# A change to a kernel

A Trainium2 kernel in raw Bass. Each change is traced through the code before it is run; then its result is given, and at the end why.

## The inputs

The reference program's inputs, by name, type and shape:

~~~text
x: float32 [3125, 256]
src: int32 [50000]
dst: int32 [50000]
edge_type_2: int32 [50000]
edge_weight: float32 [50000]
L0_gnn_W_src: float32 [256, 256]
L0_gnn_W_dst: float32 [256, 256]
L0_gnn_att_src: float32 [2, 8, 32]
L0_gnn_att_dst: float32 [2, 8, 32]
L0_gnn_bias: float32 [256]
L0_gnn_ln1_g: float32 [256]
L0_gnn_ln1_b: float32 [256]
L0_gnn_ln2_g: float32 [256]
L0_gnn_ln2_b: float32 [256]
L0_gnn_ffn_W1: float32 [1024, 256]
L0_gnn_ffn_b1: float32 [1024]
L0_gnn_ffn_W2: float32 [256, 1024]
L0_gnn_ffn_b2: float32 [256]
L0_ffn_gate_w: float32 [256, 16]
L0_ffn_gate_b: float32 [16]
L0_ffn_w1: float32 [16, 256, 512]
L0_ffn_b1: float32 [16, 512]
L0_ffn_w2: float32 [16, 512, 256]
L0_ffn_b2: float32 [16, 256]
L0_ffn_gamma: float32 [256]
L0_ffn_beta: float32 [256]
~~~

## The kernel

This version passes the check below. Parts that the changes do not touch are left out, as marked.

~~~python
import concourse.bass as bass
from concourse import mybir
from contextlib import ExitStack
P = 128
N_NODES = 3125
BLOCKS = -(-N_NODES // P)
ROWS = BLOCKS * P
N_EDGES = 50000
EDGE_TILES = -(-N_EDGES // P)
NO_NODE = (BLOCKS + 1) * P
D = 256
KD = D // P
H, C = 8, 32
# ... lines 14 to 16 left out
EXPERTS, FE = 16, 512
KE = FE // P
EPS = 1e-5
LOT = P // H
LOTS = -(-(EDGE_TILES + BLOCKS) // LOT)
SLOTS = LOTS * LOT
SLOT_GROUPS = -(-SLOTS // P)
NEG = -3.0e38
ROW = D + 2 * H
SUMS = ROW + 1
ASSIGN = 2 * BLOCKS
# ... lines 28 to 35 stand in the diff
ARENA = 48500
fp32 = mybir.dt.float32
bf16 = mybir.dt.bfloat16
u32 = mybir.dt.uint32
i32 = mybir.dt.int32
ALU = mybir.AluOpType
ACT = mybir.ActivationFunctionType
AX = mybir.AxisListType.X
def take(eng, sem, n=1):
    eng.wait_ge(sem, n)
    eng.sem_inc(sem, -n)
class Chain:
    def __init__(self, eng, sem):
        self.eng, self.sem, self.n = eng, sem, 0
# ... lines 50 to 53 left out
    def also(self, ins):
        ins.then_inc(self.sem, 1)
        self.n += 1
    def close(self):
        self.eng.wait_ge(self.sem, self.n)
        self.eng.sem_inc(self.sem, -self.n)
        self.n = 0
def numbers(nc, eng, row, most):
    _, got = nc.values_load_multi_w_load_instructions(
        row, engines=[eng.engine], min_val=0, max_val=most,
        skip_runtime_bounds_check_because="the numbers are clamped on the chip when they are made")
    return got
def build(nc, a, out, scratch):
    ctx = ExitStack()
    with ctx:
        def sem(name):
            return ctx.enter_context(nc.semaphore(name))
        def sb(name, shape, dt=fp32):
            return ctx.enter_context(nc.sbuf_tensor(name, shape, dt))
        banks = [ctx.enter_context(nc.psum_tensor(f"bank{i}", [P, 512], fp32)) for i in range(8)]
        ident = sb("ident", [P, P])
        ones = sb("ones", [P, P])
        from_on = sb("from_on", [P, P])
        lane = sb("lane", [P, P])
        part = sb("part", [P, 1])
        heads = sb("heads", [P, KD, H])
        arena = sb("arena", [P, ARENA])
        def at(off, *dims, dt=fp32):
            n = 1
            for d in dims:
                n *= d
            assert off + n <= ARENA, (off, n)
            v = arena[:, off:off + n]
            if dt != fp32:
                v = v.bitcast(dt)
            if len(dims) == 2:
                v = v.rearrange("p (a b) -> p a b", b=dims[1])
            elif len(dims) == 3:
                v = v.rearrange("p (a b c) -> p a b c", b=dims[1], c=dims[2])
            return v
# ... lines 94 to 97 left out
        dtab = sb("dtab", [P, BLOCKS, 3 * H])
# ... lines 99 to 130 left out
        def stats_to_scales(v, link, st, mn, rs, t):
            link(v.tensor_tensor(mn, st[:, :, 1], st[:, :, 4], ALU.add))
            link(v.tensor_tensor(t, st[:, :, 1], st[:, :, 4], ALU.subtract))
# ... lines 134 to 138 left out
        src_at = sb("src_at", [P, SLOTS], u32)
        neglocal = sb("neglocal", [P, SLOTS])
        kind = sb("kind", [P, SLOTS])
        weight = sb("weight", [P, SLOTS])
        blk = sb("blk", [P, SLOTS], i32)
        dmask = sb("dmask", [P, LOT])
        hsel = sb("hsel", [P, H])
        hselT = sb("hselT", [H, P])
        lastrow_i = at(o, EDGE_TILES, dt=i32)[0:1, :]; o += EDGE_TILES
# ... lines 148 to 156 left out
        raw = [at(o + i * SLOT_GROUPS * P, SLOT_GROUPS, P, dt=dt) for i, dt in enumerate((i32, i32, i32, fp32))]
# ... lines 158 to 167 left out
        assert o <= WIDE_AT, o
# ... lines 169 to 179 left out
        with nc.Block() as block:
# ... lines 181 to 204 left out
            def _(g):
# ... lines 206 to 210 left out
                link(g.iota(lane[:, :], pattern=[[1, P]], base=0, channel_multiplier=0,
                            allow_small_or_imprecise_dtypes=True))
                link.also(g.iota(part[:, :], pattern=[[1, 1]], base=0, channel_multiplier=1,
                                 allow_small_or_imprecise_dtypes=True))
                link.also(g.affine_select(out=ident[:, :], in_=ident[:, :], compare_op=ALU.not_equal, fill=1.0,
                                          base=0, pattern=[[-1, P]], channel_multiplier=1))
                link.also(g.affine_select(out=from_on[:, :], in_=from_on[:, :], compare_op=ALU.is_ge, fill=0.0,
                                          base=0, pattern=[[-1, P]], channel_multiplier=1))
                link(g.affine_select(out=heads[:, :, :], in_=heads[:, :, :], compare_op=ALU.is_ge, fill=0.0,
                                     base=0, pattern=[[P, KD], [-C, H]], channel_multiplier=1))
                link(g.affine_select(out=heads[:, :, :], in_=heads[:, :, :], compare_op=ALU.is_ge, fill=0.0,
                                     base=C - 1, pattern=[[-P, KD], [C, H]], channel_multiplier=-1))
                link.close()
                g.sem_inc(s_const, 1)
                g.iota(tilerow, pattern=[[1, EDGE_TILES]], base=0, channel_multiplier=0,
                       allow_small_or_imprecise_dtypes=True).then_inc(s_iota, 1)
                g.wait_ge(s_iota, 1)
                g.iota(slot_no, pattern=[[P, SLOT_GROUPS]], base=0, channel_multiplier=1,
                       allow_small_or_imprecise_dtypes=True).then_inc(s_iota, 1)
                g.wait_ge(s_stile, 1)
                for i, name in enumerate(("src", "dst", "kind", "weight")):
                    for q in range(SLOT_GROUPS):
                        g.indirect_dma_start(out=raw[i][:, q, :], out_offset=None, in_=a[name],
                                             in_offset=bass.IndirectOffsetOnAxis(ap=slot_tile_i[:, q:q + 1], axis=0)
                                             ).then_inc(s_rec, 16)
            @block.vector
            def _(v):
# ... lines 238 to 247 left out
                def normalise(first, last, n):
                    v.wait_ge(s_std, n)
                    link(v.reciprocal(rstd[:, first:last], rstd[:, first:last]))
                    for b in range(first, last):
                        v.tensor_scalar(xb[:, b, :], xb[:, b, :], mean[:, b:b + 1], rstd[:, b:b + 1],
                                        ALU.subtract, ALU.mult).then_inc(s_ln, 1)
# ... lines 254 to 264 left out
                v.sem_inc(s_attm, 1)
# ... lines 266 to 270 left out
                link(v.tensor_scalar(slot_tile, slot_tile, float(EDGE_TILES - 1), None, ALU.min))
# ... lines 272 to 277 left out
                link.also(v.tensor_tensor(wv[:, :, ROW + H:], vec[:, :, 3 * H:], wv[:, :, ROW:ROW + H], ALU.subtract))
                link(v.tensor_tensor(by_head[:, :, :, C + 1], vec[:, :, H:2 * H], by_head[:, :, :, C], ALU.subtract))
                v.sem_inc(s_vc, 1)
                link(v.tensor_tensor(slot_blk, slot_no, slot_tile, ALU.subtract))
                link(v.tensor_scalar(slot_off, slot_blk, float(P), None, ALU.mult))
# ... lines 283 to 285 left out
                v.sem_inc(s_diag, 1)
# ... lines 287 to 289 left out
                link.also(v.tensor_copy(hselT[:, :].rearrange("p (s h) -> p s h", h=H), ident[0:H, 0:H].unsqueeze(1).to_broadcast([H, LOT, H])))
                link.also(v.tensor_copy(wide.rearrange("p m (s h) -> p (m s) h", h=H), ident[:, :].unsqueeze(2).to_broadcast([P, P, H])))
                v.wait_ge(s_bbc, 1)
                link.also(v.tensor_scalar(blk[:, :], banks[6][:, 0:SLOTS], float(BLOCKS - 1), None, ALU.min))
# ... lines 294 to 298 left out
                for q in range(SLOT_GROUPS):
                    link.also(v.tensor_scalar(rlocal[:, q, :], rdst[:, q, :], slot_off[:, q:q + 1], None, ALU.subtract))
                v.wait_ge(dve_step, link.n)
                link(v.tensor_scalar(rok, rlocal, 0.0, None, ALU.is_ge))
                link(v.scalar_tensor_tensor(out=rok, in0=rlocal, scalar=float(P), in1=rok, op0=ALU.is_lt, op1=ALU.mult))
# ... lines 304 to 307 left out
                v.sem_inc(s_rows, 1)
                for i, dst in enumerate((src_at, neglocal, kind, weight)):
                    v.wait_ge(s_rt, i + 1)
                    v.tensor_copy(dst[:, :], banks[6 + i % 2][:, 0:SLOTS]).then_inc(s_rtc, 1)
                v.wait_ge(s_pjc, BLOCKS)
                own = proj[:, :, 0:ROW].rearrange("p b (h c) -> p b h c", c=C + 2)[:, :, :, C]
                link.also(v.tensor_copy(dtab[:, :, 0:2 * H], proj[:, :, ROW:]))
                link(v.tensor_tensor(dtab[:, :, 2 * H:], own, proj[:, :, ROW:ROW + H], ALU.add))
                link(v.scalar_tensor_tensor(out=dtab[:, :, 2 * H:], in0=dtab[:, :, 2 * H:], scalar=0.2,
                                            in1=dtab[:, :, 2 * H:], op0=ALU.mult, op1=ALU.max))
                link.close()
# ... lines 319 to 412 left out
        assert o <= acc_at, o
# ... lines 414 to 416 left out
        ccut = at(o, 2 * SLOTS + 1)[0:H]; o += 2 * SLOTS + 1
# ... lines 418 to 420 left out
        cends = at(o, LOTS, LOT, 2); o += 2 * SLOTS
        ekey = at(o, 2 * SLOTS)[0:H]; o += 2 * SLOTS
        assert o <= WIDE_AT, o
# ... lines 424 to 429 left out
        assert o <= ARENA, o
        xln = at(2 * BLOCKS * D, BLOCKS, D)
        EARLY_GROUPS = 2
        assert (2 * BLOCKS + EARLY_GROUPS * GROUP) * D <= RING * LOT * SUMS
# ... lines 434 to 437 left out
        def spread(vec, n=BLOCKS):
            return vec.unsqueeze(1).to_broadcast([P, n, D])
# ... lines 440 to 472 left out
        with nc.Block() as block:
            @block.sync
            def _(sp):
                for n in range(LOTS):
# ... lines 477 to 479 left out
                    sp.dma_start(hotT[:, n % TURNED, :, :].rearrange("p s e -> p (s e)"),
                                 lot_rows.to_broadcast([P, LOT * P])).then_inc(s_turned[n % TURNED], 16)
                    if n == TURNED:
# ... lines 483 to 486 left out
                        for i in range(6):
                            sp.dma_start(vecs[:, i, :], a["vecs"][i:i + 1, :].to_broadcast([P, D])).then_inc(s_vec, 16)
# ... lines 489 to 493 left out
            def _(g):
                for n in range(LOTS):
                    for s in range(LOT):
                        if n >= RING and s % 4 == 0:
                            g.wait_ge(s_sum, (n - RING) * LOT + s + 4)
                        g.indirect_dma_start(out=xg[:, n % RING, s, 0:ROW], out_offset=None, in_=scratch["xs"],
                                             in_offset=bass.IndirectOffsetOnAxis(ap=src_at[:, n * LOT + s:n * LOT + s + 1], axis=0)
# ... lines 501 to 507 left out
            def _(v):
# ... lines 509 to 512 left out
                link.also(v.memset(ccut[:, 2 * SLOTS:], NEG))
                link.also(v.memset(xg[:, :, :, ROW:], 1.0))
                v.wait_ge(s_keyc, 8)
                v.tensor_tensor(cends, dmask[:, :].unsqueeze(1).unsqueeze(3).to_broadcast([P, LOTS, LOT, 2]),
                                tkey[:, :, 0:P:P - 1].unsqueeze(2).to_broadcast([P, LOTS, LOT, 2]), ALU.mult).then_inc(s_cend, 1)
# ... lines 518 to 521 left out
                link.also(v.tensor_copy(ekey[:, 512:], banks[5][0:H, 0:2 * SLOTS - 512]))
                link.also(v.tensor_scalar(dlane, banks[6][0:H, 0:LOTS], -1.0, None, ALU.mult))
                v.wait_ge(dve_step, link.n)
                link(v.tensor_tensor(ccut[:, 1:2 * SLOTS], ekey[:, 1:], ekey[:, 0:2 * SLOTS - 1], ALU.not_equal))
                link.also(v.tensor_scalar(ccut[:, 1:2 * SLOTS], ccut[:, 1:2 * SLOTS], NEG, None, ALU.mult))
                link.also(v.memset(acc, 0.0))
                v.wait_ge(dve_step, link.n)
                v.sem_inc(s_ready, 1)
                def adder(n):
                    into = numbers(nc, v, blk[0:1, n * LOT:(n + 1) * LOT], BLOCKS - 1)
                    def add(s):
# ... lines 533 to 536 left out
                        sums = acc[:, bass.ds(into[s], 1), :]
                        v.tensor_tensor(sums, sums, banks[2 + j % SUM_BANKS][:, 0:SUMS].unsqueeze(1), ALU.add).then_inc(s_add, 1)
                    return add
                def lot(n, add):
# ... lines 541 to 552 left out
                    link.also(v.tensor_tensor(typed, terms[:, :, :, 1], kind[:, slots].unsqueeze(2).to_broadcast([P, LOT, H]), ALU.mult))
# ... lines 554 to 570 left out
                    v.tensor_tensor(placed, dmask[:, :].unsqueeze(2).to_broadcast([P, LOT, 2]),
                                    ends[:, ::-1].unsqueeze(1).to_broadcast([P, LOT, 2]), ALU.mult).then_inc(s_ends, 1)
# ... lines 573 to 580 left out
                    if n:
# ... lines 582 to 585 left out
                        link.also(v.tensor_tensor(drop, before, carried, ALU.subtract))
                        add(12)
                        v.wait_ge(dve_step, link.n)
                        v.scalar_tensor_tensor(out=faded, in0=lane[0:H, :], scalar=dlane[:, n - 1:n], in1=drop.to_broadcast([H, P]),
                                               op0=ALU.is_equal, op1=ALU.mult).then_inc(s_faded, 1)
                        add(13)
                    v.wait_ge(s_cout, n + 1)
                    link.also(v.tensor_tensor(picked_in, banks[0][:, 2 * P:2 * P + 2 * LOT].rearrange("p (s e) -> p e s", e=2),
                                              dmask[:, :].unsqueeze(1).to_broadcast([P, 2, LOT]), ALU.mult))
# ... lines 595 to 602 left out
                    link.also(v.tensor_tensor(diff[:, :, :, 0], alpha, got, ALU.subtract))
                    v.tensor_tensor(diff[:, :, :, 1], own, got, ALU.subtract).then_inc(s_diff, 1)
                    if n:
                        v.wait_ge(s_fade, n)
                        v.wait_ge(s_add, n * LOT)
                        sums = acc[:, bass.ds(first_of[n], 1), 0:ROW].rearrange("p o (h c) -> p (o h) c", c=C + 2)
                        link.also(v.tensor_tensor(sums, sums, fade.unsqueeze(2).to_broadcast([P, H, C + 2]), ALU.mult))
                    v.wait_ge(s_exp, n + 1)
                    v.wait_ge(dve_step, link.n)
                    link(v.tensor_tensor(scaled, heads_of(r, 0, LOT)[:, :, :, C], weight[:, slots].unsqueeze(2).to_broadcast([P, LOT, H]), ALU.mult))
                    next_add = None
                    for q in range(QUADS):
                        rows = heads_of(r, 4 * q, 4 * q + 4)[:, :, :, 0:C]
                        v.tensor_tensor(rows, rows, scaled[:, 4 * q:4 * q + 4, :].unsqueeze(3).to_broadcast([P, 4, H, C]), ALU.mult).then_inc(s_row, 1)
                        if q == 1:
                            next_add = adder(n)
                            if n + 1 < LOTS:
                                first_of[n + 1], = numbers(nc, v, blk[0:1, (n + 1) * LOT:(n + 1) * LOT + 1], BLOCKS - 1)
# ... lines 621 to 627 left out
                v.wait_ge(s_add, SLOTS)
                link.close()
            @block.scalar
            def _(s):
# ... lines 632 to 636 left out
                def onehots(n, q):
# ... lines 638 to 642 left out
                    s.sem_inc(act_step, -4)
                    four = hot[:, n % HOTS, 4 * q:4 * q + 4, :]
                    s.activation(four, four, ACT.Relu, bias=1.0, scale=-1.0).then_inc(s_hot, 1)
                def turned(n, q):
# ... lines 647 to 649 left out
                    s.activation(four, four, ACT.Abs, bias=part[:, :]).then_inc(act_step, 1)
                    s.wait_ge(act_step, 1)
                    s.sem_inc(act_step, -1)
# ... lines 653 to 687 left out
            def _(pe):
# ... lines 689 to 697 left out
                pe.matmul(banks[5][0:H, 0:2 * SLOTS - 512], hsel[:, :], placed_keys[:, 512:], start=True, stop=True).then_inc(s_ckey, 1)
                pe.matmul(banks[6][0:H, 0:LOTS], ident[:, P - 1:P].to_broadcast([P, H]), neglocal[:, LOT - 1:SLOTS:LOT], start=True, stop=True).then_inc(s_ckey, 1)
                def select(n, q, rows):
                    u = n * QUADS + q
                    pe.wait_ge(s_hotc, u + 1)
                    for j in range(4):
                        s = 4 * q + j
                        last = pe.matmul(banks[1][:, s * 3 * H:(s + 1) * 3 * H], hotT[:, n % TURNED, s, :],
                                         dtab[:, bass.ds(rows[s], 1), :], start=True, stop=True)
# ... lines 707 to 717 left out
                def blocks_of(n):
                    return numbers(nc, pe, blk[0:1, n * LOT:(n + 1) * LOT], BLOCKS - 1)
# ... lines 720 to 772 left out
        assert o <= acc_at, o
        o = acc_at + BLOCKS * SUMS
        logits = at(o, BLOCKS, EXPERTS); o += BLOCKS * EXPERTS
        assert o <= early_at
        top = kind[:, 0:BLOCKS * 8].rearrange("p (b n) -> p b n", n=8)
        topi = weight[:, 0:BLOCKS * 8].bitcast(u32).rearrange("p (b n) -> p b n", n=8)
        gw = neglocal[:, 0:KD * EXPERTS].rearrange("p (k e) -> p k e", k=KD)
        gb = neglocal[:, KD * EXPERTS:(KD + 1) * EXPERTS]
        gamma = neglocal[:, (KD + 1) * EXPERTS:(KD + 1) * EXPERTS + D]
# ... lines 782 to 810 left out
        with nc.Block() as block:
            @block.sync
            def _(sp):
# ... lines 814 to 822 left out
                sp.dma_start(gb, a["gate_b"].to_broadcast([P, EXPERTS])).then_inc(s_gw, 16)
                sp.dma_start(beta, a["evecs"][1:2, :].to_broadcast([P, D])).then_inc(s_gw, 16)
                sp.dma_start(gamma, a["evecs"][0:1, :].to_broadcast([P, D])).then_inc(s_gw, 16)
# ... lines 826 to 831 left out
            def _(p):
                link = Chain(p, pool_step)
                def own_part(g):
# ... lines 835 to 838 left out
                    self_weights = wself[:, rows, :].rearrange("p t h -> p (t h)").unsqueeze(2).to_broadcast([P, GROUP * H, C])
# ... lines 840 to 857 left out
                link.close()
# ... lines 859 to 902 left out
            def _(v):
# ... lines 904 to 906 left out
                link.also(v.tensor_scalar(none_in, count, 0.0, None, ALU.is_equal))
                link(v.tensor_scalar(rcount, count, 1.0, None, ALU.max))
                link(v.reciprocal(rcount, rcount))
                link(v.tensor_tensor(wself, by_head[:, :, :, C + 1], none_in.unsqueeze(2).to_broadcast([P, BLOCKS, H]), ALU.add))
                link(v.tensor_tensor(wself, wself, rcount.unsqueeze(2).to_broadcast([P, BLOCKS, H]), ALU.mult))
# ... lines 912 to 914 left out
                v.sem_inc(s_self, 1)
                v.sem_inc(s_downfree, GROUP)
# ... lines 917 to 923 left out
                def normed(g, n, src, gain, shift, dst):
                    for b in range(g * GROUP, (g + 1) * GROUP):
                        link.also(v.scalar_tensor_tensor(out=src[:, b, 0:D], in0=src[:, b, 0:D], scalar=mean[:, n, b:b + 1], in1=gain,
                                                         op0=ALU.subtract, op1=ALU.mult))
# ... lines 928 to 932 left out
                def attention(g):
                    rows = of_group(g)
                    got = h1[:, rows, :]
                    if g == 0:
                        v.wait_ge(s_nin[0], 32)
                        v.wait_ge(s_biased, EARLY_GROUPS)
                        link(v.tensor_tensor(got.rearrange("p t (h c) -> p (t h) c", c=C),
                                             own_in[0].rearrange("p t (h c) -> p (t h) c", c=C + 2)[:, :, 0:C],
                                             wself[:, rows, :].rearrange("p t h -> p (t h)").unsqueeze(2).to_broadcast([P, GROUP * H, C]), ALU.mult))
                        v.sem_inc(s_own, 1)
# ... lines 943 to 945 left out
                    link(v.tensor_tensor(got.rearrange("p t (h c) -> p t h c", c=C), by_head[:, rows, :, 0:C],
                                         rden[:, rows, :].unsqueeze(3).to_broadcast([P, GROUP, H, C]), ALU.mult))
# ... lines 948 to 951 left out
                def first_norm(g):
# ... lines 953 to 957 left out
                    v.sem_inc(s_hs, 1)
                    v.sem_inc(s_hs_pe, 1)
                def residual(g):
                    v.wait_ge(s_keep, g + 1)
                    for j in range(GROUP):
# ... lines 963 to 965 left out
                        v.sem_inc(s_downfree, 1)
                        link.also(v.bn_stats(stats[:, 1, b, :], xln[:, b, :]))
                    scales(g, 1, s_var2)
                def second_norm(g):
# ... lines 970 to 972 left out
                    v.sem_inc(s_x1, 1)
# ... lines 974 to 976 left out
                def third_norm(g):
                    one_over(g, 2, s_std3)
                    for b in range(g * GROUP, (g + 1) * GROUP):
                        link.also(v.tensor_scalar(h1[:, b, :], x1[:, b, :], mean[:, 2, b:b + 1], rstd[:, 2, b:b + 1], ALU.subtract, ALU.mult))
                    v.wait_ge(dve_step, link.n)
                    v.sem_inc(s_xn, 1)
                def choose(g):
# ... lines 984 to 987 left out
                    link(v.tensor_tensor(logits[:, rows, :], banks[3 + g][:, 0:GROUP * EXPERTS].rearrange("p (b e) -> p b e", e=EXPERTS),
                                         gb.unsqueeze(1).to_broadcast([P, GROUP, EXPERTS]), ALU.add))
# ... lines 990 to 1012 left out
                link.close()
            @block.tensor
            def _(pe):
                def turn():
                    take(pe, s_hs_pe)
# ... lines 1018 to 1022 left out
                def up():
                    take(pe, s_ftc, 3)
                    turned_in = fturn.rearrange("p (k j) e -> p k (j e)", k=KD)
                    for f in range(KF):
                        for u in range(2):
                            if f >= 1:
                                take(pe, s_gelu)
# ... lines 1030 to 1033 left out
                def down(j):
                    if j == 0:
                        take(pe, s_downfree, GROUP)
                        take(pe, s_gelu, 2)
# ... lines 1038 to 1062 left out
                def gate(g):
# ... lines 1064 to 1066 left out
                    for j in range(GROUP):
                        for k in range(KD):
                            last = pe.matmul(banks[3 + g][:, j * EXPERTS:(j + 1) * EXPERTS], gturn[:, g % 2, k * GROUP + j, :], gw[:, k, :],
# ... lines 1070 to 1072 left out
                gate_turn(0)
                for g in range(GROUPS - 2):
                    pe.wait_ge(s_gtc, 3 * (g + 1))
                    gate_turn(g + 1)
                    gate(g)
                pe.wait_ge(s_gtc, 3 * (GROUPS - 1))
                gate_turn(GROUPS - 1)
                gate(GROUPS - 2)
# ... lines 1081 to 1111 stand in the diff
        combine_at = o + 2 * BLOCKS * D
        CHUNKS = [(0, 2), (2, GROUP)] + [(g * GROUP, (g + 1) * GROUP) for g in range(1, GROUPS)]
        s_y = [sem(f"expert_rows_loaded{c}") for c in range(len(CHUNKS))]
        s_eps = sem("epsilon_ready")
        whole = N_NODES // P
        s_w1 = [sem(f"first_weights_loaded{j}") for j in range(WBUFS)]
# ... lines 1118 to 1130 stand in the diff
        HEAD = EXPERTS // TURN
        HOTS = 10
        HCHUNKS = ASSIGN // HOTS
        EH = EXPERTS // 2
        o = rings_end
        hits = at(o, ASSIGN * P // 2, dt=bf16).rearrange("p (j u t) -> p j u t", u=2, t=TILES); o += ASSIGN * P // 2
        hot = at(o, ASSIGN * P // 2, dt=bf16).rearrange("p (j n) -> p j n", n=P)
        chosen = at(o, ASSIGN * EXPERTS // 2, dt=bf16).rearrange("p (e j) -> p e j", j=ASSIGN)
        upto = at(o + ASSIGN * EXPERTS // 2, EXPERTS, ASSIGN)
# ... lines 1140 to 1174 stand in the diff
        s_ranks = sem("ranks_ready")
        s_hit = sem("tile_hits_ready")
        s_mark = sem("tile_hits_numbered")
        s_lanes = sem("lane_onehots_ready")
        s_owner = sem("tile_owners_ready")
        s_expert = sem("tile_experts_by_lane")
        s_expert_row = sem("tile_experts_turned")
        s_texp = sem("tile_experts_ready")
        s_rowin = sem("tile_rows_ready")
        s_ew = sem("second_weights_loaded")
        def first_weights(sp, i, j):
            e, = numbers(nc, sp, texp[0:1, bass.ds(i * TURN + j, 1)], EXPERTS - 1)
            sp.dma_start(w1buf[:, j % WBUFS, :, :], a["ew1"].rearrange("e (k p) f -> p e k f", p=P)[:, bass.ds(e, 1), :, :]
                         .rearrange("p e k f -> p (e k) f")).then_inc(s_w1[j % WBUFS], 16)
        def tile_in(g, j):
            g.indirect_dma_start(out=ein[:, j % TURN, :], out_offset=None, in_=scratch["xn"],
                                 in_offset=bass.IndirectOffsetOnAxis(ap=row_in[:, j:j + 1], axis=0)
                                 ).then_inc(s_ein[j % TURN], 16)
# ... lines 1193 to 1198 left out
        assert o <= ARENA - D
# ... lines 1200 to 1205 left out
        s_gain9 = sem("ln4_gained")
        s_fin = sem("result_ready")
        s_out = sem("result_stored")
        eps = row_out[:, 0:1].bitcast(fp32)
        PAIRS = (GROUP + 1) // 2
        def mixed(b):
            g, j = divmod(b, GROUP)
            return banks[(PAIRS * g + j // 2) % 8][:, j % 2 * D:(j % 2 + 1) * D]
# ... lines 1214 to 1228 stand in the diff
                        take(sp, s_w1free)
                        first_weights(sp, i, j)
                for j in range(WBUFS, TURN):
                    take(sp, s_w1free)
                    first_weights(sp, TURNS - 1, j)
                for j in range(OUTS):
                    sp.wait_ge(s_eys[j], 16 * (TILES // OUTS))
                for c, (first, last) in enumerate(CHUNKS):
# ... lines 1237 to 1241 left out
                            sp.dma_start(buf[0:N_NODES - whole * P, whole, :], rows[0:N_NODES - whole * P, whole, :]).then_inc(s_y[c], 16)
                stores = [(g * GROUP, (g + 1) * GROUP, g + 1) for g in range(GROUPS - 1)]
                stores += [(BLOCKS - GROUP, BLOCKS - GROUP + 2, GROUPS + 1), (BLOCKS - GROUP + 2, whole, GROUPS + GROUP - 2)]
                for first, last, done in stores:
                    sp.wait_ge(s_fin, done)
                    sp.dma_start(out[first * P:last * P, :].rearrange("(t p) d -> p t d", p=P), yn[:, first:last, :]).then_inc(s_out, 16)
                sp.wait_ge(s_fin, GROUPS + GROUP - 1)
                sp.dma_start(out[whole * P:, :], yn[0:N_NODES - whole * P, whole, :]).then_inc(s_out, 16)
# ... lines 1250 to 1271 stand in the diff
                for g in range(GROUPS):
                    rows = of_group(g)
                    link(gp.tensor_tensor(x1[:, rows, :], x1[:, rows, :], spread(beta, GROUP), ALU.add))
                link.close()
                def tile_out(j):
                    gp.indirect_dma_start(out=scratch["y"], out_offset=bass.IndirectOffsetOnAxis(ap=row_out[:, j:j + 1], axis=0),
                                         in_=eout[:, j % OUTS, :], in_offset=None).then_inc(s_eys[j % OUTS], 16)
                for j in range(TILES):
                    if j + TURN < TILES:
                        take(gp, s_einfree)
                        tile_in(gp, j + TURN)
                    if j >= 2:
                        gp.wait_ge(s_eys[(j - 2) % OUTS], 16 * ((j - 2) // OUTS + 1))
                        gp.sem_inc(s_eofree, 1)
                    take(gp, s_eyc)
                    tile_out(j)
                for j in range(TILES - 2, TILES):
                    gp.wait_ge(s_eys[j % OUTS], 16 * (j // OUTS + 1))
                gp.memset(eps, EPS).then_inc(s_eps, 1)
                for g in range(GROUPS):
                    for b in range(g * GROUP, (g + 1) * GROUP):
                        gp.wait_ge(s_nr9, b + 1)
                        gp.tensor_tensor(yn[:, b, :], yn[:, b, :], gamma, ALU.mult).then_inc(s_gain9, 1)
            @block.vector
            def _(v):
                link = Chain(v, dve_step)
                link.also(v.tensor_copy(topf[:, 0, :], topi[:, :, 0]))
                link.also(v.tensor_copy(topf[:, 1, :], topi[:, :, 1]))
                link.also(v.tensor_scalar(real, part[:, :], float(N_NODES - (BLOCKS - 1) * P), None, ALU.is_lt))
                v.tensor_tensor(mixw[:, 1, :], top[:, :, 1], top[:, :, 0], ALU.subtract).then_inc(s_e2, 1)
                v.wait_ge(dve_step, link.n)
                link(v.tensor_tensor(chosen, lane[:, 0:EXPERTS].unsqueeze(2).to_broadcast([P, EXPERTS, ASSIGN]),
                                     topf.rearrange("p k b -> p (k b)").unsqueeze(1).to_broadcast([P, EXPERTS, ASSIGN]), ALU.is_equal))
                last_block = chosen[:, :, BLOCKS - 1:ASSIGN:BLOCKS]
# ... lines 1306 to 1319 stand in the diff
                def flat(u):
                    return upto[:, u * EH:(u + 1) * EH, :].rearrange("p e j -> p (e j)")
                v.wait_ge(s_ranks, 2)
                for u in range(2):
                    link.also(v.tensor_tensor_scan(flat(u), carry, banks[4 + u][:, 0:EH * ASSIGN], 0.0, ALU.mult, ALU.add))
                v.wait_ge(dve_step, link.n)
                link(v.tensor_scalar(ntile_i, upto[:, :, ASSIGN - 1], float(P - 1), None, ALU.add))
                v.wait_ge(s_ranks, 4)
                link.also(v.tensor_single_scalar(ntile_i, ntile_i, 7, ALU.arith_shift_right))
                link.also(v.tensor_tensor(flat(0), flat(0), banks[2][:, 0:EH * ASSIGN], ALU.add))
                v.wait_ge(dve_step, link.n - 1)
                link.also(v.tensor_copy(ntile, ntile_i))
                link.also(v.tensor_tensor(flat(1), flat(1), banks[3][:, 0:EH * ASSIGN], ALU.add))
                v.wait_ge(dve_step, link.n - 1)
                link(v.tensor_tensor_scan(cum, ones[:, 0:EXPERTS], ntile, 0.0, ALU.mult, ALU.add))
                link.also(v.tensor_scalar(full, cum, part[:, :], None, ALU.is_le))
                link(v.tensor_tensor(base, cum, ntile, ALU.subtract))
                link.also(v.tensor_reduce(expert_at, full, AX, ALU.add))
                link(v.tensor_scalar(base, base, float(P), None, ALU.mult))
                v.tensor_scalar(expert_at, expert_at, float(EXPERTS - 1), None, ALU.min).then_inc(s_expert, 1)
                link(v.tensor_tensor(upto, upto, base.unsqueeze(2).to_broadcast([P, EXPERTS, ASSIGN]), ALU.add))
                link(v.tensor_tensor(upto, upto, chosen, ALU.mult))
                link(v.tensor_reduce(posf, upto.rearrange("p e j -> p j e"), AX, ALU.add))
                last_block = posf[:, BLOCKS - 1:ASSIGN:BLOCKS]
                link(v.tensor_tensor(last_block, last_block, spare, ALU.add))
                link(v.tensor_copy(post_i, posf))
                link(v.tensor_single_scalar(post_i, post_i, 7, ALU.arith_shift_right))
                link(v.tensor_copy(post, post_i))
                link(v.scalar_tensor_tensor(out=posl, in0=post, scalar=-float(P), in1=posf, op0=ALU.mult, op1=ALU.add))
                for c in range(HCHUNKS):
                    cols = slice(c * HOTS, (c + 1) * HOTS)
# ... lines 1351 to 1357 stand in the diff
                    v.tensor_scalar(hot[:, j, :], laneb, posl[:, j:j + 1], float(j + 1), ALU.is_equal, ALU.mult).then_inc(s_lanes, 1)
                v.wait_ge(s_owner, 1)
                got_column, got_lane = banks[0][:, 0:TILES], banks[0][:, TILES:2 * TILES]
                link.also(v.tensor_scalar(column, got_column, 1.0, None, ALU.max))
                link.also(v.tensor_scalar(second, got_column, BLOCKS + 0.5, -float(ROWS), ALU.is_gt, ALU.mult))
                v.wait_ge(dve_step, link.n - 1)
                link.also(v.reciprocal(recip, column))
                link.also(v.scalar_tensor_tensor(out=nowhere, in0=got_column, scalar=0.0, in1=nowhere, op0=ALU.is_equal, op1=ALU.mult))
                v.wait_ge(dve_step, link.n - 1)
                link(v.tensor_tensor(recip, recip, got_lane, ALU.mult))
                link(v.scalar_tensor_tensor(out=owner, in0=column, scalar=float(P), in1=recip, op0=ALU.mult, op1=ALU.add))
# ... lines 1369 to 1394 stand in the diff
                    v.wait_ge(s_gain9, GROUP * (g + 1))
                    v.tensor_tensor(yn[:, rows, :], yn[:, rows, :], x1[:, rows, :], ALU.add).then_inc(s_fin, 1)
                for g in range(GROUPS):
                    rows = of_group(g)
                    for b in range(g * GROUP, (g + 1) * GROUP):
                        v.wait_ge(s_mixed, g * GROUP + min((b % GROUP // 2 + 1) * 2, GROUP))
                        link.also(v.bn_stats(stats[:, b, :], mixed(b)))
                    v.wait_ge(dve_step, link.n)
                    st, mn, rs, t = stats[:, rows, :], mean[:, rows], rstd[:, rows], tmp1[:, rows]
                    link.also(v.tensor_tensor(t, st[:, :, 1], st[:, :, 4], ALU.subtract))
# ... lines 1405 to 1418 left out
                link.close()
            @block.scalar
            def _(s):
                s.activation(onesb, ones[:, :], ACT.Copy).then_inc(s_narrow, 1)
                s.activation(from_onb, from_on[:, :], ACT.Copy).then_inc(s_narrow, 1)
                s.wait_ge(s_e2, 1)
                s.activation(mixw[:, 1, :], mixw[:, 1, :], ACT.Exp).then_inc(s_e2x, 1)
                for c in range(HCHUNKS):
                    cols = slice(c * HOTS, (c + 1) * HOTS)
                    s.wait_ge(s_hit, c + 1)
                    s.activation(hits[:, cols, 1, :], hits[:, cols, 0, :], ACT.Copy, scale=part[:, :]).then_inc(s_mark, 1)
                def turned_copy(j):
                    take(s, s_et)
                    s.activation(eturn[:, j % 2, :, :].rearrange("p k n -> p (k n)"), banks[j % 2][:, 0:D], ACT.Copy).then_inc(s_etc, 1)
                def clip(i, j):
                    e, = numbers(nc, s, texp[0:1, bass.ds(i * TURN + j, 1)], EXPERTS - 1)
                    take(s, s_eh)
                    for k in range(KE):
                        s.activation(ehturn[:, j % 2, k, :], banks[2 + j % 2][:, k * P:(k + 1) * P], ACT.Relu,
                                     bias=eb1[:, bass.ds(e, 1), k]).then_inc(s_er, 1)
                def tile(i, j, turn_next=True, clip_next=True):
                    if turn_next:
                        turned_copy(j)
# ... lines 1442 to 1448 stand in the diff
                with s.Fori(0, TURNS - 1) as i:
                    for j in range(TURN):
                        tile(i, j)
                for j in range(TURN):
                    tile(TURNS - 1, j, j + 2 < TURN, j + 1 < TURN)
                s.wait_ge(s_eps, 1)
                for g in range(GROUPS):
# ... lines 1456 to 1462 left out
            def _(pe):
                pe.wait_ge(s_chosen, 1)
                pe.wait_ge(s_narrow, 2)
                for bank, which in ((4, onesb), (2, from_onb)):
                    for u in range(2):
                        part_of = chosen[:, u * EH:(u + 1) * EH, :].rearrange("p e j -> p (e j)")
                        pe.matmul(banks[bank + u][:, 0:EH * ASSIGN], which, part_of, start=True, stop=True).then_inc(s_ranks, 1)
                pe.wait_ge(s_expert, 1)
                pe.matmul(banks[1][:, 0:P], expert_at.to_broadcast([P, P]), ident[:, :], start=True, stop=True).then_inc(s_expert_row, 1)
                for j in range(ASSIGN):
# ... lines 1473 to 1475 left out
                    last = pe.matmul(banks[0][:, 0:2 * TILES], hot[:, j, :], hits[:, j, :, :].rearrange("p u t -> p (u t)"),
                                     start=(j == 0), stop=(j == ASSIGN - 1))
                last.then_inc(s_owner, 1)
                def turn_in(loads, j):
                    pe.wait_ge(s_ein[j % TURN], 16 * loads)
                    for k in range(KD):
                        last = pe.transpose(banks[j % 2][:, k * P:(k + 1) * P], ein[:, j % TURN, k * P:(k + 1) * P], ident[:, :])
                    last.then_inc(s_et, 1)
                def first_product(i, j):
                    take(pe, s_etc)
                    pe.sem_inc(s_einfree, 1)
                    take(pe, s_w1[j % WBUFS], 16)
                    hid = banks[2 + j % 2][:, :]
                    for f in range(KE):
                        for k in range(KD):
                            last = pe.matmul(hid[:, f * P:(f + 1) * P], w1buf[:, j % WBUFS, k, f * P:(f + 1) * P],
                                             eturn[:, j % 2, k, :], start=(k == 0), stop=(k == KD - 1))
                    last.then_inc(s_eh, 1)
                def tile(i, j, turn_next=True, first_next=True):
                    if turn_next:
                        turn_in(i + 1 + (j + 2) // TURN, j + 2)
                    if first_next:
# ... lines 1498 to 1513 stand in the diff
                pe.wait_ge(s_ew, 16 * EXPERTS)
                for i in range(HEAD):
                    for j in range(TURN):
                        tile(i, j)
                with pe.Fori(HEAD, TURNS - 1) as i:
                    for j in range(TURN):
                        tile(i, j)
                for j in range(TURN):
                    tile(TURNS - 1, j, j + 2 < TURN, j + 1 < TURN)
# ... lines 1523 to 1534 left out
def kernel(**inputs):
# ... lines 1536 to 1548 left out
    arrays.update({
        "vecs": np.stack([g["L0_gnn_" + k] for k in ("bias", "ln1_g", "ln1_b", "ln2_g", "ln2_b", "ffn_b2")]),
        "ffn_W1T": g["L0_gnn_ffn_W1"].T, "ffn_W2T": g["L0_gnn_ffn_W2"].T, "ffn_b1": g["L0_gnn_ffn_b1"].reshape(KF, P).T,
        "gate_w": g["L0_ffn_gate_w"], "gate_b": g["L0_ffn_gate_b"].reshape(1, EXPERTS),
        "ew1": g["L0_ffn_w1"], "ew2": g["L0_ffn_w2"], "ebias": g["L0_ffn_b2"], "eb1": g["L0_ffn_b1"].reshape(EXPERTS * KE, P).T,
# ... lines 1554 to 1559 left out
    scratch = {k: nc.dram_tensor(k + "_t", s, f32, kind="Internal").ap() for k, s in
               {"xs": (ROWS, ROW), "xln": (ROWS, D),
                "xn": (ROWS, D), "slots": (SLOT_GROUPS * P, P), "y": (2 * ROWS + TILES * P, D)}.items()}
# ... lines 1563 to 1566 left out
~~~

## The check

Each version is built for the chip and then run in the instruction-level simulator with its race detector on. The run must end, and the outputs must be finite and agree with the reference within bounds. A version can fail by a data race, a semaphore race, a deadlock, NaN or inf, wrong values, a read of memory that it has not written, or a refusal by the build. The simulator fills memory that was never written with NaN and refuses most reads of bytes that still belong to an earlier tile.

## Change 1, to the kernel above

~~~diff
--- before.py
+++ after.py
@@ -28,8 +28,6 @@
 TURN = 8
 TILES = -(-((2 * N_NODES + EXPERTS * (P - 1)) // P) // TURN) * TURN
 TILES_AHEAD = TILES + 2
-PARTS = 3
-QUAD = 32
 GROUP = 5
 GT = GROUP * P
 GROUPS = BLOCKS // GROUP
@@ -1081,31 +1079,25 @@
                 gate(GROUPS - 1)
         kept_end = 2 * BLOCKS * D
         ew_at = ARENA - EXPERTS * KE * D
-        NB = D
-        bias_at = ew_at - 2 * NB
-        biases = at(bias_at, NB)[0:PARTS * QUAD]
-        bpart = at(bias_at + NB, NB // 2, dt=bf16)[0:PARTS * QUAD]
-        bparts = at(bias_at + NB + NB // 2, NB // 2, dt=bf16)[0:PARTS * QUAD]
         ew2 = at(ew_at, EXPERTS, KE * D)
         mixw = sb("mixw", [P, 2, BLOCKS])
         texp = sb("texp", [P, TILES_AHEAD], i32)
         row_in = sb("row_in", [P, TILES], u32)
         row_out = sb("row_out", [P, TILES], u32)
         eb1 = sb("eb1", [P, EXPERTS, KE])
-        pick = sb("pick", [PARTS * QUAD, TILES_AHEAD], bf16)
         o = kept_end
         ein = at(o, TURN, D); o += TURN * D
         eturn = at(o, 2, KD, P); o += 2 * KD * P
         ehturn = at(o, 2, KE, P); o += 2 * KE * P
-        PICKS = 4
         OUTS = 4
         eout = at(o, OUTS, D); o += OUTS * D
         WBUFS = 4
         w1buf = at(o, WBUFS, KD, FE); o += WBUFS * KD * FE
-        epick = at(o, PICKS * P // 2, dt=bf16)[0:PARTS * QUAD].rearrange("p (u n) -> p u n", u=PICKS); o += PICKS * P // 2
         rings_end = o
         mixers = at(o, 2 * BLOCKS, P); o += 2 * BLOCKS * P
-        assert o <= bias_at
+        late_at = o
+        biases = at(late_at, EXPERTS, D)
+        assert late_at + EXPERTS * D <= ew_at
         ya = at(kept_end, BLOCKS, D)
         yb = at(o, BLOCKS, D)
         yn = at(o + BLOCKS * D, BLOCKS, D)
@@ -1118,13 +1110,14 @@
         s_w1free = sem("first_weights_used")
         s_ein = [sem(f"expert_tile_loaded{j}") for j in range(TURN)]
         s_einfree = sem("expert_tile_used")
-        s_epick = sem("expert_picked")
         s_et = sem("expert_tile_turned")
         s_etc = sem("expert_turned_copied")
         s_eh = sem("expert_hidden_ready")
         s_er = sem("expert_hidden_clipped")
         s_ey = sem("expert_product_ready")
         s_eyc = sem("expert_output_ready")
+        s_evicted = sem("expert_product_biased")
+        s_eyfree = sem("expert_product_used")
         s_eys = [sem(f"expert_output_stored{j}") for j in range(OUTS)]
         s_eofree = sem("expert_output_free")
         TURNS = TILES // TURN
@@ -1140,35 +1133,39 @@
         carry = at(o + ASSIGN * EXPERTS // 2 * 3, EH * ASSIGN)
         assert ASSIGN * EXPERTS // 2 * 3 + EH * ASSIGN <= ASSIGN * P // 2
         o += ASSIGN * P // 2
-        laneb = at(o, P // 2, dt=bf16); o += P // 2
-        onesb = at(o, P // 2, dt=bf16); o += P // 2
-        from_onb = at(o, P // 2, dt=bf16); o += P // 2
-        topf = at(o, 2, BLOCKS); o += 2 * BLOCKS
-        ntile = at(o, EXPERTS); o += EXPERTS
-        ntile_i = at(o, EXPERTS, dt=i32); o += EXPERTS
-        cum = at(o, EXPERTS); o += EXPERTS
-        base = at(o, EXPERTS); o += EXPERTS
-        posf = at(o, ASSIGN); o += ASSIGN
-        post_i = at(o, ASSIGN, dt=i32); o += ASSIGN
-        post = at(o, ASSIGN); o += ASSIGN
-        posl = at(o, ASSIGN); o += ASSIGN
-        nowhere = at(o, TILES); o += TILES
-        column = at(o, TILES); o += TILES
-        recip = at(o, TILES); o += TILES
-        owner = at(o, TILES); o += TILES
-        second = at(o, TILES); o += TILES
-        real = at(o, 1); o += 1
-        spare = at(o, 2); o += 2
-        inpart = at(o, 1); o += 1
-        full = at(o, EXPERTS); o += EXPERTS
-        expert_at = at(o, 1); o += 1
-        tile_exp = at(o, TILES_AHEAD); o += TILES_AHEAD
-        assert o <= bias_at
+        assert o <= late_at
+        homes = [dtab[:, :, :].rearrange("p b n -> p (b n)"), blk[:, :].bitcast(fp32)]
+        room = [0, 0]
+        def small(home, n, dt=fp32):
+            v = homes[home][:, room[home]:room[home] + n]
+            room[home] += n
+            assert room[home] <= (BLOCKS * 3 * H, SLOTS)[home]
+            return v if dt == fp32 else v.bitcast(dt)
+        laneb = small(0, P // 2, dt=bf16)
+        onesb = small(0, P // 2, dt=bf16)
+        from_onb = small(0, P // 2, dt=bf16)
+        topf = small(0, 2 * BLOCKS).rearrange("p (k b) -> p k b", b=BLOCKS)
+        ntile = small(0, EXPERTS)
+        ntile_i = small(0, EXPERTS, dt=i32)
+        cum = small(0, EXPERTS)
+        base = small(0, EXPERTS)
+        posf = small(0, ASSIGN)
+        post_i = small(0, ASSIGN, dt=i32)
+        post = small(0, ASSIGN)
+        posl = small(0, ASSIGN)
+        nowhere = small(0, TILES)
+        column = small(1, TILES)
+        recip = small(1, TILES)
+        owner = small(1, TILES)
+        second = small(1, TILES)
+        real = small(1, 1)
+        spare = small(1, 2)
+        full = small(1, EXPERTS)
+        expert_at = small(1, 1)
         s_tile = sem("tile_numbers_ready")
         s_narrow = sem("narrow_constants_ready")
-        s_bclear = sem("bias_rows_cleared")
-        s_bias = sem("biases_loaded")
-        s_split = sem("biases_split")
+        s_bias = sem("first_biases_loaded")
+        s_bias2 = sem("second_biases_spread")
         s_e2 = sem("second_difference_ready")
         s_e2x = sem("second_exponential_ready")
         s_chosen = sem("choices_ready")
@@ -1214,15 +1211,14 @@
         with nc.Block() as block:
             @block.sync
             def _(sp):
-                sp.wait_ge(s_bclear, 1)
-                for n in range(PARTS):
-                    sp.dma_start(biases[n * QUAD:n * QUAD + EXPERTS, :], a["ebias"]).then_inc(s_bias, 16)
                 sp.dma_start(eb1[:, :, :].rearrange("p e k -> p (e k)"), a["eb1"]).then_inc(s_bias, 16)
                 for e in range(EXPERTS):
                     if e == EXPERTS // 2:
                         sp.wait_ge(s_texp, 1)
                         for j in range(WBUFS):
                             first_weights(sp, 0, j)
+                        sp.dma_start(biases.rearrange("p e d -> p (e d)"), a["ebias"].rearrange("(a e) d -> a (e d)", a=1)
+                                     .to_broadcast([P, EXPERTS * D])).then_inc(s_bias2, 16)
                     sp.dma_start(ew2[:, e, :].rearrange("p (k f) -> p k f", k=KE), a["ew2"][e].rearrange("(k p) f -> p k f", p=P)).then_inc(s_ew, 16)
                 with sp.Fori(0, TURNS - 1) as i:
                     for j in range(WBUFS, TURN + WBUFS):
@@ -1250,22 +1246,11 @@
                 sp.wait_ge(s_out, 16 * (len(stores) + 1))
             @block.gpsimd
             def _(gp):
-                gp.memset(biases, 0.0).then_inc(s_bclear, 1)
                 gp.memset(carry, 1.0).then_inc(s_tile, 1)
                 gp.iota(nowhere, pattern=[[P, TILES]], base=2 * ROWS, channel_multiplier=1,
                        allow_small_or_imprecise_dtypes=True).then_inc(s_tile, 1)
                 gp.tensor_copy(laneb, lane[:, :]).then_inc(s_tile, 1)
                 link = Chain(gp, pool_step)
-                gp.wait_ge(s_bias, 16 * (PARTS + 1))
-                link(gp.tensor_copy(bpart, biases))
-                link(gp.tensor_copy(bparts[0:QUAD], bpart[0:QUAD]))
-                link(gp.tensor_tensor(biases, biases, bpart, ALU.subtract))
-                link(gp.tensor_copy(bpart, biases))
-                link(gp.tensor_copy(bparts[QUAD:2 * QUAD], bpart[QUAD:2 * QUAD]))
-                link(gp.tensor_tensor(biases, biases, bpart, ALU.subtract))
-                link(gp.tensor_copy(bparts[2 * QUAD:], biases[2 * QUAD:]))
-                link.close()
-                gp.sem_inc(s_split, 1)
                 gp.wait_ge(s_rowin, 1)
                 for j in range(TURN):
                     tile_in(gp, j)
@@ -1306,14 +1291,10 @@
                 v.tensor_scalar(last_block, last_block, real, None, ALU.mult).then_inc(s_chosen, 1)
                 for n in range(2):
                     link.also(v.tensor_scalar(spare[:, n:n + 1], part[:, :], float((TILES + n) * P), None, ALU.add))
-                link.also(v.tensor_copy(inpart, part[:, :]))
                 v.wait_ge(dve_step, link.n)
                 for n in range(2):
                     link.also(v.scalar_tensor_tensor(out=spare[:, n:n + 1], in0=real, scalar=0.0, in1=spare[:, n:n + 1],
                                                      op0=ALU.is_equal, op1=ALU.mult))
-                for n in range(1, PARTS):
-                    rows = inpart[n * QUAD:(n + 1) * QUAD]
-                    link.also(v.tensor_scalar(rows, rows, -float(n * QUAD), None, ALU.add))
                 v.wait_ge(s_tile, 3)
                 link.also(v.memset(carry.rearrange("p (e j) -> p e j", j=ASSIGN)[:, :, 0:1], 0.0))
                 v.wait_ge(dve_step, link.n)
@@ -1351,7 +1332,6 @@
                     v.tensor_tensor(hits[:, cols, 0, :], laneb[:, 0:TILES].unsqueeze(1).to_broadcast([P, HOTS, TILES]),
                                     post[:, cols].unsqueeze(2).to_broadcast([P, HOTS, TILES]), ALU.is_equal).then_inc(s_hit, 1)
                 v.wait_ge(s_expert_row, 1)
-                link.also(v.tensor_copy(tile_exp, banks[1][:, 0:TILES_AHEAD]))
                 link(v.tensor_copy(texp[:, :], banks[1][:, 0:TILES_AHEAD]))
                 v.sem_inc(s_texp, 1)
                 for j in range(ASSIGN):
@@ -1369,26 +1349,27 @@
                 link(v.scalar_tensor_tensor(out=row_in[:, :], in0=owner, scalar=0.25 - P, in1=second, op0=ALU.add, op1=ALU.add))
                 v.sem_inc(s_rowin, 1)
                 link.also(v.scalar_tensor_tensor(out=row_out[:, :], in0=owner, scalar=0.25 - P, in1=nowhere, op0=ALU.add, op1=ALU.add))
-                link.also(v.tensor_scalar(pick[:, :], tile_exp[0:PARTS * QUAD], inpart[0:PARTS * QUAD], None, ALU.is_equal))
                 v.wait_ge(s_e2x, 1)
                 link(v.tensor_scalar(mixw[:, 0, :], mixw[:, 1, :], 1.0, None, ALU.add))
                 link(v.reciprocal(mixw[:, 0, :], mixw[:, 0, :]))
                 link(v.tensor_tensor(mixw[:, 1, :], mixw[:, 1, :], mixw[:, 0, :], ALU.mult))
                 link.close()
                 v.sem_inc(s_eofree, OUTS)
-                def picked(i, j):
-                    v.tensor_copy(epick[:, j % PICKS, :], pick[:, bass.ds(i * TURN + j, 1)].to_broadcast([PARTS * QUAD, P])).then_inc(s_epick, 1)
-                picked(0, 0)
-                picked(0, 1)
                 for n in range(2):
                     v.tensor_tensor(mixers[:, n * BLOCKS:(n + 1) * BLOCKS, :], ident[:, :].unsqueeze(1).to_broadcast([P, BLOCKS, P]),
                                     mixw[:, n, :].unsqueeze(2).to_broadcast([P, BLOCKS, P]), ALU.mult).then_inc(s_mixers, 1)
+                v.wait_ge(s_bias2, 16)
+                v.sem_inc(s_eyfree, 2)
                 with v.Fori(0, TURNS) as i:
                     for j in range(TURN):
+                        e, = numbers(nc, v, texp[0:1, bass.ds(i * TURN + j, 1)], EXPERTS - 1)
                         take(v, s_eofree)
                         take(v, s_ey)
-                        v.tensor_copy(eout[:, j % OUTS, :], banks[6 + j % 2][:, 0:D]).then_inc(s_eyc, 1)
-                        picked(i, j + 2)
+                        v.tensor_tensor(eout[:, j % OUTS, :].unsqueeze(1), banks[6 + j % 2][:, 0:D].unsqueeze(1),
+                                        biases[:, bass.ds(e, 1), :], ALU.add).then_inc(s_evicted, 1)
+                        take(v, s_evicted)
+                        v.sem_inc(s_eyc, 1)
+                        v.sem_inc(s_eyfree, 1)
                 link = Chain(v, dve_step)
                 def finish(g):
                     rows = of_group(g)
@@ -1442,7 +1423,7 @@
                     if clip_next:
                         clip(i, j + 1)
                 s.wait_ge(s_texp, 1)
-                s.wait_ge(s_bias, 16 * (PARTS + 1))
+                s.wait_ge(s_bias, 16)
                 turned_copy(0)
                 turned_copy(1)
                 clip(0, 0)
@@ -1498,16 +1479,14 @@
                         first_product(i, j + 1)
                     e, = numbers(nc, pe, texp[0:1, bass.ds(i * TURN + j, 1)], EXPERTS - 1)
                     prod = banks[6 + j % 2][:, 0:D]
-                    take(pe, s_epick)
-                    pe.matmul(prod, epick[:, j % PICKS, :], bparts[:, :], start=True, stop=False)
                     take(pe, s_er, KE)
+                    take(pe, s_eyfree)
                     pe.sem_inc(s_w1free, 1)
                     for k in range(KE):
                         last = pe.matmul(prod, ehturn[:, j % 2, k, :], ew2[:, bass.ds(e, 1), k * D:(k + 1) * D],
-                                         start=False, stop=(k == KE - 1))
+                                         start=(k == 0), stop=(k == KE - 1))
                     last.then_inc(s_ey, 1)
                 pe.wait_ge(s_texp, 1)
-                pe.wait_ge(s_split, 1)
                 turn_in(1, 0)
                 turn_in(1, 1)
                 first_product(0, 0)
~~~

### Trace

1. Hunks in order.
 - Constants: `PARTS` and `QUAD` go.
 - Layout: the split-bias buffers, `pick` and `epick` go; `biases` becomes `at(late_at, EXPERTS, D)` on all partitions.
 - Semaphores: `s_epick` goes; `s_evicted` and `s_eyfree` come.
 - Scratch: the small buffers move from the arena into `dtab` and `blk`; `inpart` and `tile_exp` go; `s_bclear` and `s_split` go; `s_bias2` comes.
 - sync: three bias loads become one broadcast load after `s_texp`.
 - gpsimd: the memset and the split chain go.
 - vector: the `inpart`, `tile_exp` and `pick` work goes; eviction becomes an add of `biases[:, bass.ds(e, 1), :]` to banks 6/7.
 - scalar: the wait becomes `s_bias` 16.
 - tensor: the bias matmul goes; `start=(k == 0)`; `take(pe, s_eyfree)` comes.

2. Arena sums. BLOCKS = 25 and D = 256. TILES: (6250 + 2032)//128 = 64, which gives 64; TILES_AHEAD is 66. `kept_end` is 12800 and `ew_at` is 48500 - 16384 = 32116. `ein` ends at 14848, `eturn` at 15360, `ehturn` at 16384, `eout` at 17408, `w1buf` at 21504, and `mixers` at 27904. `biases` covers 27904 to 32000, and 32000 <= 32116 holds by 116 floats. `hits` ends at 24704 and `hot` at 27904, so `assert o <= late_at` holds with equality. `combine_at` is 40704, 256 lower than before.

3. Rooms in `small`. Home 0 holds 25 * 24 = 600 floats. The total is 3 * 64 + 50 + 4 * 16 + 4 * 50 + 64 = 570, which fits. Home 1 holds SLOTS: 391 edge tiles and 25 blocks give 26 lots of 16, so 416. Use is 4 * 64 + 1 + 2 + 16 + 1 = 276, which fits. Every slice starts on a whole fp32 word, so the bf16 and i32 views are aligned.

4. Are `dtab` and `blk` still live? The last printed readers are `dtab[:, bass.ds(rows[s], 1), :]` in the tensor stream and `numbers(... blk[0:1, ...])` in the edge block, two `nc.Block()`s earlier. In the last block no printed line reads them under the old names. `top`, `topi`, `gw`, `gb` and `gamma` lie in `kind`, `weight` and `neglocal`. The definition of `beta` lies in left-out lines, and gpsimd reads it in the last block; a home in `blk` or `dtab` would clash. No printed line shows one, so this stays an unseen risk.

5. Writers before readers in the new homes. `nowhere` and `laneb` come from gpsimd with `s_tile`, and vector does `v.wait_ge(s_tile, 3)`; the three remaining increments are `carry`, `nowhere` and `laneb`. `onesb` and `from_onb` are written by ScalarE, and tensor waits `s_narrow` 2. `real`, `spare`, `topf` and `expert_at` keep their writers under the same names. The removed `inpart` and `tile_exp` had only the removed `pick` as consumer among the printed lines. Removing an `also` lowers `link.n` and the increments together, so the relative waits such as `link.n - 1` still name the same instructions.

6. The bias load. `a["ebias"]` is built from `L0_ffn_b2`; with EXPERTS by D it becomes a 1 by 4096 row, broadcast over 128 partitions into a contiguous 4096-float row. A DMA source may repeat, and the destination names each element once. Does anything else use 27904 to 32000 then? The old scratch there has moved. `yb`, at 27904, is loaded late: sync first waits `s_eys[j]` at 16 * (TILES // OUTS) = 256 for all four slots. Each store follows `s_eyc`, which follows the completed add, so the last bias read precedes that overwrite.

7. Who waits for the biases? Vector does `v.wait_ge(s_bias2, 16)`, and one DMA alone increments that semaphore, so 16 means all landed, as the Trainium skill's DMA page says. Can this cycle? Sync reaches the load after `s_texp`, which vector raises before its mixers; `first_weights(sp, 0, j)` takes nothing. Sync then issues the load without depending on vector again. No cycle exists. ScalarE's `s_bias` wait of 16 matches the single `eb1` load, the only printed increment left.

8. Eviction operands. The output is `eout` as [P,1,256] in SBUF, in0 a bank 6/7 view [P,1,256], in1 `biases` [P,1,256]. One input is PSUM and one SBUF; the PSUM page allows VectorE one tensor input from PSUM. The two inputs both start at partition 0. The dynamic index has the same form as `acc[:, bass.ds(into[s], 1), :]`. `e` comes from `texp`, written by vector itself under `link(...)` before `s_texp`; `expert_at` is clamped to 15, so `e` stays inside 16 rows.

9. Banks 6 and 7 by count. Vector gives 2. Tile 0 takes one and writes bank 6; tile 1 takes the other and writes bank 7, leaving 0. Tile 2 needs the increment after tile 0's add, and `take(v, s_evicted)` waits for that add's completion before `v.sem_inc(s_eyfree, 1)`. So bank 6 is rewritten only after it has been read. Tile 33 reuses bank 7 after tile 31's add in the same way. Tile 63 takes the increment of tile 61; 2 are left over at the end, which no printed wait reads. In the reverse direction `take(v, s_ey)` follows the last matmul's own increment, and matmuls complete in order.

10. Semaphore ownership. `s_evicted` rises and falls only around one vector add at a time, so it goes 0, 1, 0. All `s_eyfree` increments come from vector, and only tensor decrements. `s_eyc` now rises from the sequencer, but after the completion wait, so the PSUM page's warning on trailing increments does not bite.

11. PSUM flags. Before, the bias matmul opened the group. Now `start=(k == 0)` opens it, k = 1 to 3 accumulate, and k = 3 stops. Each bank holds one group, in columns 0 to 255, so no other open group loses its bits. The product plus an fp32 bias is the same sum as before.

12. Could the new take stall tensor? Tile 0 needs vector to pass `s_mixers` work and `s_bias2`. Vector's earlier wait on `s_owner` is fed by tensor before the tile loop, `s_e2x` by ScalarE before its own loop. Vector holds `s_eofree` = 4 from the start, then 62 from gpsimd; 64 are taken. `s_w1free` is raised after the take, and sync needs it only for weights beyond the first four tiles, of which tensor holds enough for tile 0 and 1. No ring closes.

13. Removed gpsimd work. `s_split` loses its waiter and its increment together, and so does `s_bclear`. gpsimd goes straight to `s_rowin`, which vector raises without gpsimd beyond `s_tile`.

14. `mixers` over `hits` and `hot`: vector waits `s_owner` before writing them, and that increment sits on the last matmul that reads both. Their relation is unchanged.

15. Weighing. No printed line yields a fault; space, counts and orders close. The riskiest new access is the vector read of `biases` with late bytes reused by `yb`, closed by `v.wait_ge(s_bias2, 16)` and the `s_eys` waits. The doubt left is an unseen tenant of `dtab` or `blk`, which would give wrong values or a race. The forecast is a pass.

Verdict before the run: it passes the check (chance of passing: 77 in 100).

### Result

The version passed the check. It also gave the right result on a Trainium2 chip.

## Why change 1 passed

A near version failed with a data race:

~~~text
PsumBankConflict: PSUM bank conflict (core 0): PE WRITE(bank6) and the earlier DVE READ(bank6) both use PSUM bank 6, partitions 0-31, and nothing orders them: the earlier instruction is DVE instruction #1742 and engine PE is only synchronized with DVE instructions through #1735.
Prior Instruction I-18470 : DVE TensorTensor out=[dt.float32@arena_set+16384:[[48500, 128], [1, 256]]] in=[dt.float32@bank6_set:[[512, 128], [1, 256]], dt.float32@arena_set:R[DVE_tmp_18477][[48500, 128], [1, 256]]] op=AluOpType.add  update:S[expert_output_ready]++1
[cut]
~~~

From that version to this one:

~~~diff
--- before.py
+++ after.py
@@ -1117,4 +1117,6 @@
         s_ey = sem("expert_product_ready")
         s_eyc = sem("expert_output_ready")
+        s_evicted = sem("expert_product_biased")
+        s_eyfree = sem("expert_product_used")
         s_eys = [sem(f"expert_output_stored{j}") for j in range(OUTS)]
         s_eofree = sem("expert_output_free")
@@ -1358,4 +1360,5 @@
                                     mixw[:, n, :].unsqueeze(2).to_broadcast([P, BLOCKS, P]), ALU.mult).then_inc(s_mixers, 1)
                 v.wait_ge(s_bias2, 16)
+                v.sem_inc(s_eyfree, 2)
                 with v.Fori(0, TURNS) as i:
                     for j in range(TURN):
@@ -1364,5 +1367,8 @@
                         take(v, s_ey)
                         v.tensor_tensor(eout[:, j % OUTS, :].unsqueeze(1), banks[6 + j % 2][:, 0:D].unsqueeze(1),
-                                        biases[:, bass.ds(e, 1), :], ALU.add).then_inc(s_eyc, 1)
+                                        biases[:, bass.ds(e, 1), :], ALU.add).then_inc(s_evicted, 1)
+                        take(v, s_evicted)
+                        v.sem_inc(s_eyc, 1)
+                        v.sem_inc(s_eyfree, 1)
                 link = Chain(v, dve_step)
                 def finish(g):
@@ -1475,4 +1481,5 @@
                     prod = banks[6 + j % 2][:, 0:D]
                     take(pe, s_er, KE)
+                    take(pe, s_eyfree)
                     pe.sem_inc(s_w1free, 1)
                     for k in range(KE):
~~~

The easiest place to break was the reuse of banks 6 and 7. In the passing kernel, `picked(i, j + 2)` followed the copy out of `banks[6 + j % 2]` on the vector queue. Tensor's `take(pe, s_epick)` stood before the bias matmul that opened the next product in that bank. That take was also what held tensor behind the eviction; the change removes it.

The near version shows the gap. Its add increments only `expert_output_ready`, which gpsimd takes. The message names that add, #1742, reading bank 6 into arena offset 16384, which is slot 0 of `eout`. A PE write to bank 6 is ordered only through #1735. The PE instruction is cut; it is likely a product matmul two tiles later.

This version adds `take(pe, s_eyfree)` before the matmuls. Vector gives 2 at the start, one per bank. It gives another only after `take(v, s_evicted)`, so after the add has completed. Tile 2 therefore cannot open bank 6 before tile 0's add has read it.

The rule comes from the message and the PSUM page: two engines on one bank and quadrant must be ordered, and the chip does not arbitrate. The near version on a chip: not run.

The trace in hindsight. Step 9 decided it, with step 10 for the split into `s_evicted` and `s_eyfree`. The recount agrees: 2 + 64 increments of `s_eyfree` against 64 takes leave 2; `biases` ends at 32000, below 32116; the rooms use 570 of 600 and 276 of 416.

No step names the order that the removed `take(pe, s_epick)` gave for banks 6 and 7, though step 9 shows its replacement.

Step 4 rested on left-out lines for the home of `beta`. The pass shows no clash met in the simulated run, and the chip's right result is evidence of its own.

To carry over. When a change removes a producer whose semaphore another engine took before reusing a PSUM bank, check which wait now holds that engine's next write behind the last read of the bank.
